# A change to a kernel

A Trainium2 kernel in raw Bass for eight cores. Each change is traced through the code before it is run; then its result is given, and at the end why.

## The inputs

From the reference program:

~~~python
kernel_name = 'mk_rec_standalone_d1_rec_r8_43b0fc'
~~~

The reference program's inputs, by name, type and shape, before any split over the cores:

~~~text
r_dense: float32 [2048, 13]
r_sparse_idx: int32 [2048, 26]
L0_rec_bias: float32 [1, 1]
L0_rec_emb_tables: float32 [26, 12500, 64]
L0_rec_lin_tables: float32 [26, 12500]
L0_rec_Wd: float32 [13, 64]
L0_rec_Wld: float32 [13, 1]
L0_rec_bld: float32 [1]
L0_rec_W1: float32 [1728, 1024]
L0_rec_W2: float32 [1024, 512]
L0_rec_W3: float32 [512, 256]
L0_rec_Wout: float32 [256, 1]
~~~

## The kernel

This version passes the check below.

~~~python
from contextlib import ExitStack
import concourse.bass as bass
from concourse import mybir
F32 = mybir.dt.float32
F32R = mybir.dt.float32r
I32 = mybir.dt.int32
BF16 = mybir.dt.bfloat16
ALU = mybir.AluOpType
ACT = mybir.ActivationFunctionType
AX = mybir.AxisListType
P = 128
CORES = 8
BATCH, FEATURES, VOCAB, DIM, ND = 2048 // CORES, 26, 12500, 64, 13
H1, H2, H3 = 1024, 512, 256
TILES = BATCH // P
ROW = DIM + 1
AUG = ND + 2
FPC = P // DIM
CHUNKS = FEATURES // FPC
PAIR = FPC * ROW
EMB = slice(1, 1 + P)
STEPS = TILES * CHUNKS
BANK = 512
HALVES = H1 // BANK
K2, K3 = H1 // P, H2 // P
PIECE = 2 * P
Q1, Q2 = H1 // PIECE, H2 // PIECE
XRING = 4
STAGES = 4
EARLY = 2
AHEAD = 4
S_SPACED, FILL = 2, 600
DEEP, PLACES = 2, 4
BLOCKS = [(0, 4), (4, 8), (8, 12), (12, 13)]
NB = len(BLOCKS)
PARTS = NB + 1
UNITS = CHUNKS + 1
DENSE_UNIT = 6
UNIT_OF = [c if c < DENSE_UNIT else c + 1 for c in range(CHUNKS)]
W1_PARTS = [(0, 1), (1, 2), (2, 4), (4, 6), (6, 8), (8, 10), (10, 12), (12, 14), (14, 16), (16, 18)]
PART_OF = [next(j for j, (u0, u1) in enumerate(W1_PARTS) if u0 <= u < u1) for u in range(UNITS + 4)]
DENSE_WITH = {8: 0, CHUNKS + 3: 1}
KPU = H1 // H2
ALL_UNITS = UNITS + K2 // KPU
W3_BEHIND = 18
SQUARES_WITH = {CHUNKS + 1: (0, 1), CHUNKS + 2: (2, 3)}
S_HIDDEN1 = CHUNKS
S_LAYER2 = CHUNKS + 1
S_FM = CHUNKS + 2
S_RELU2 = S_LAYER2 + K2
S_LAYER3 = S_RELU2 + 1
FM_SUM, FM_Y = 2, 4
def deepfm(nc, table, idx, dense_t, dense_w, w1, w2, w3, out):
    with ExitStack() as ctx:
        def sb(name, shape, dt):
            return ctx.enter_context(nc.sbuf_tensor(name, shape, dt))
        def sem(name):
            return ctx.enter_context(nc.semaphore(name))
        w1_hi, w1_lo = sb("w1_hi", [P, UNITS, H1], F32R), sb("w1_lo", [P, UNITS, H1], F32R)
        stage = sb("stage", [P, STAGES, H1], F32)
        w2_hi, w2_lo = sb("w2_hi", [P, K2, H2], F32R), sb("w2_lo", [P, K2, H2], F32R)
        w3_all = sb("w3_all", [P, (K3 + 1) * H3], F32)
        w3_sb = w3_all[:, 0:K3 * H3].rearrange("p (k n) -> p k n", n=H3)
        wo = w3_all[:, K3 * H3:]
        raw_idx = sb("raw_idx", [P, TILES, FEATURES], I32)
        feature = sb("feature", [P, TILES, FEATURES], I32)
        table_of = sb("table_of", [P, TILES, FEATURES], F32)
        held_idx = sb("held_idx", [P, TILES, FEATURES], F32)
        rows = sb("rows", [P, TILES, FEATURES], I32)
        emb = sb("emb", [P, TILES, CHUNKS, PAIR], F32)
        ident = sb("ident", [P, P], F32)
        fill = sb("fill", [P, FILL], F32)
        dense = sb("dense", [AUG, BATCH], F32)
        dw = sb("dw", [AUG, P + 1], F32)
        xd = sb("xd", [P, BATCH], F32R)
        x_hi, x_lo = sb("x_hi", [P, XRING, P], F32R), sb("x_lo", [P, XRING, P], F32R)
        hidden1 = sb("hidden1", [P, H1], F32)
        hidden2, products = hidden1[:, 0:H2], hidden1[:, H2:H2 + H3]
        h1_hi, h1_lo = sb("h1_hi", [P, K2, P], F32R), sb("h1_lo", [P, K2, P], F32R)
        h2_t = sb("h2_t", [P, K3, P], F32)
        junk = sb("junk", [P, BANK], BF16)
        part = sb("part", [P, PARTS + 1, PAIR], F32)
        sum_pair = sb("sum_pair", [P, PAIR], F32)
        sum_e = sb("sum_e", [P, DIM], F32)
        linear = sb("linear", [P, TILES], F32)
        sq_parts = sb("sq_parts", [P, TILES, PARTS], F32)
        sq = sb("sq", [P, TILES], F32)
        sum_sq = sb("sum_sq", [P, TILES], F32)
        shallow = sb("shallow", [P, TILES], F32)
        deep = sb("deep", [P, TILES], F32)
        y = sb("y", [P, TILES], F32)
        acc1 = ctx.enter_context(nc.psum_tensor("acc1", [P, TILES, HALVES, BANK], F32))
        late = ctx.enter_context(nc.psum_tensor("late", [P, 2, BANK], F32))
        acc2, acc3 = late[:, 0, :], late[:, 1, :]
        tp = ctx.enter_context(nc.psum_tensor("tp", [P, 2, BANK], F32))
        tpd = tp[:, 1, :]
        s_idx, s_dense = sem("idx_landed"), sem("dense_landed")
        s_w3 = sem("w3_landed")
        s_w1 = [sem(f"w1_landed{j}") for j in range(len(W1_PARTS))]
        s_feature, s_ident, s_zero = sem("feature_numbered"), sem("ident_ready"), sem("part_zeroed")
        s_fill = sem("scratch_filled")
        s_calc, s_rows = sem("rows_chain"), sem("rows_ready")
        s_chunk = [sem(f"chunk_landed{s}") for s in range(STEPS)]
        s_demb, s_xdhi, s_xdlo, s_dpart = (sem("dense_embedded"), sem("xd_hi_ready"), sem("xd_lo_ready"),
                                           sem("dense_sums_copied"))
        s_t, s_xhi, s_xlo, s_xused = sem("transposed"), sem("x_hi_ready"), sem("x_lo_ready"), sem("x_used")
        s_whp, s_whi, s_wlo = sem("w1_hi_in_psum"), sem("w_hi_ready"), sem("w_lo_ready")
        s_sq, s_sums, s_fm = sem("squares_done"), sem("block_sums"), sem("fm_chain")
        s_l1, s_r1a, s_r1v = sem("l1_done"), sem("relu1_act"), sem("relu1_dve")
        s_t1, s_h1hi, s_h1lo = sem("h1_transposed"), sem("h1_hi_ready"), sem("h1_lo_ready")
        s_l2, s_r2a, s_r2v = sem("l2_done"), sem("relu2_act"), sem("relu2_dve")
        s_t2, s_h2a, s_h2v = sem("h2_transposed"), sem("h2_copied_act"), sem("h2_copied_dve")
        s_shallow = sem("shallow_chain")
        s_l3, s_deep, s_y, s_out = sem("l3_done"), sem("deep_ready"), sem("y_ready"), sem("out_landed")
        def xt(s):
            at = s // 2 % (PLACES // 2) * P
            return tp[:, s % 2, at:at + P]
        def piece1_t(t, q):
            if t == 0:
                return acc1[:, 0, q // 2, (q % 2) * PIECE:(q % 2 + 1) * PIECE]
            return tp[:, q, 0:PIECE] if q < 2 else acc1[:, 0, q - 2, 0:PIECE]
        def piece2_t(t, r):
            return acc1[:, 0, r, 0:PIECE] if t == 0 else tp[:, r, 0:PIECE]
        def acc2_half(t, r):
            if t == 0:
                return acc2[:, r * PIECE:(r + 1) * PIECE]
            return (acc2 if r == 0 else acc3)[:, 0:PIECE]
        def acc3_of(t):
            return acc3[:, 0:H3] if t == 0 else acc1[:, 1, 0, 0:H3]
        def unit_parts(u):
            if u < UNITS:
                return w1_hi[:, u, :], w1_lo[:, u, :]
            k = (u - UNITS) * KPU
            return tuple(w[:, k:k + KPU, :].rearrange("p k n -> p (k n)") for w in (w2_hi, w2_lo))
        def rounded(u):
            banks = acc1[:, 1, :, :] if u % 2 == 0 else late[:, :, :]
            return banks.rearrange("p h n -> p (h n)")
        def square_count(t, b):
            return TILES + (NB + 1) * t + b + 1
        def step_done(s):
            t, c = divmod(s, CHUNKS)
            if c == CHUNKS - 1:
                return s_l1, HALVES * (t + 1)
            return s_xused, s - t + 1
        block = ctx.enter_context(nc.Block())
        @block.sync
        def _(sp):
            sp.dma_start(raw_idx[:, :, :], idx.rearrange("(p t) f -> p t f", t=TILES)).then_inc(s_idx, 16)
            for j, (u0, u1) in enumerate(W1_PARTS):
                if u1 > STAGES:
                    sp.wait_ge(s_whi, u1 - STAGES)
                    sp.wait_ge(s_wlo, u1 - STAGES)
                at = u0 % STAGES
                w, first = (w1, 0) if u0 < UNITS else (w2, UNITS)
                sp.dma_start(stage[:, at:at + u1 - u0, :], w[:, (u0 - first) * H1:(u1 - first) * H1].rearrange(
                    "p (u n) -> p u n", n=H1)).then_inc(s_w1[j], 16)
            sp.wait_ge(s_t, W3_BEHIND)
            sp.dma_start(w3_all[:, :], w3).then_inc(s_w3, 16)
            sp.wait_ge(s_y, TILES)
            sp.dma_start(out.rearrange("(p t) o -> p (t o)", t=TILES), y[:, :]).then_inc(s_out, 16)
            sp.wait_ge(s_out, 16)
        @block.gpsimd
        def _(pool):
            pool.iota(feature[:, :, :], pattern=[[0, TILES], [1, FEATURES]], base=0,
                      channel_multiplier=0).then_inc(s_feature, 1)
            pool.memset(ident[:, :], 0.0).then_inc(s_ident, 1)
            pool.wait_ge(s_ident, 1)
            pool.affine_select(out=ident[:, :], in_=ident[:, :], compare_op=ALU.not_equal, fill=1.0, base=0,
                               pattern=[[-1, P]], channel_multiplier=1).then_inc(s_ident, 1)
            pool.wait_ge(s_rows, 1)
            for s in range(STEPS):
                t, c = divmod(s, CHUNKS)
                if s >= AHEAD:
                    pool.wait_ge(s_t, s - AHEAD + 1)
                if s >= S_SPACED:
                    if s > S_SPACED:
                        pool.wait_ge(s_fill, s - S_SPACED)
                    pool.memset(fill[:, :], 0.0).then_inc(s_fill, 1)
                for f in range(FPC):
                    row = rows[:, t, FPC * c + f:FPC * c + f + 1]
                    pool.indirect_dma_start(
                        out=emb[:, t, c, f * ROW:(f + 1) * ROW], out_offset=None, in_=table[:, :],
                        in_offset=bass.IndirectOffsetOnAxis(ap=row, axis=0)).then_inc(s_chunk[s], 16)
        @block.scalar
        def _(act):
            act.dma_start(dw[:, :], dense_w).then_inc(s_dense, 16)
            act.dma_start(dense[:, :], dense_t).then_inc(s_dense, 16)
            def square(before, x, total):
                if before > 0:
                    act.wait_ge(s_sq, before)
                shape = junk[:, 0:x.free_size()]
                if len(x.shape) == 3:
                    shape = shape.rearrange("p (c d) -> p c d", d=x.shape[2])
                nc.scalar.activation(shape, x, ACT.Square, accum_out=total).then_inc(s_sq, 1)
            def dense_squares():
                act.wait_ge(s_dpart, 1)
                for t in range(TILES):
                    square(t, part[:, t * PARTS, ROW:ROW + DIM], sq_parts[:, t, NB:NB + 1])
            def x_step(s):
                act.wait_ge(s_t, s + 1)
                if s >= XRING:
                    act.wait_ge(*step_done(s - XRING))
                nc.scalar.activation(x_hi[:, s % XRING, :], xt(s), ACT.Copy).then_inc(s_xhi, 1)
            def split_weights(u):
                act.wait_ge(s_w1[PART_OF[u]], 16)
                if u >= 2:
                    act.wait_ge(s_wlo, u - 1)
                if u < UNITS:
                    nc.scalar.activation(rounded(u).bitcast(F32R), stage[:, u % STAGES, :],
                                         ACT.Copy).then_inc(s_whp, 1)
                nc.scalar.activation(unit_parts(u)[0], stage[:, u % STAGES, :], ACT.Copy).then_inc(s_whi, 1)
            def block_squares(t, b):
                c0, c1 = BLOCKS[b]
                for cc in range(c0, c1):
                    act.wait_ge(s_chunk[t * CHUNKS + cc], 16 * FPC)
                square(square_count(t, b) - 1, emb[:, t, c0:c1, EMB], sq_parts[:, t, b:b + 1])
            def relu1(t):
                act.wait_ge(s_l1, HALVES * t + 1)
                for q in range(Q1 // 2):
                    nc.scalar.activation(hidden1[:, q * PIECE:(q + 1) * PIECE],
                                         acc1[:, t, 0, q * PIECE:(q + 1) * PIECE], ACT.Relu).then_inc(s_r1a, 1)
            def split1(t):
                for q in range(Q1):
                    act.wait_ge(s_t1, Q1 * t + (q // 2 * 2 + 2 if t == 0 else q + 1))
                    nc.scalar.activation(h1_hi[:, 2 * q:2 * q + 2, :],
                                         piece1_t(t, q).rearrange("p (k n) -> p k n", n=P),
                                         ACT.Copy).then_inc(s_h1hi, 1)
            def relu2(t):
                act.wait_ge(s_l2, 1 if t == 0 else 2)
                nc.scalar.activation(hidden2[:, 0:PIECE], acc2_half(t, 0), ACT.Relu).then_inc(s_r2a, 1)
            def copy2(t):
                act.wait_ge(s_t2, Q2 * t + 1)
                nc.scalar.activation(h2_t[:, 0:2, :], piece2_t(t, 0).rearrange("p (k n) -> p k n", n=P),
                                     ACT.Copy).then_inc(s_h2a, 1)
            def sum_squares(t):
                act.wait_ge(s_fm, FM_SUM * t + 2)
                square(square_count(t, NB) - 1, sum_e[:, :], sum_sq[:, t:t + 1])
            act.wait_ge(s_demb, 1)
            nc.scalar.activation(xd[:, :], tpd[:, 0:BATCH], ACT.Copy).then_inc(s_xdhi, 1)
            split_weights(0)
            dense_squares()
            for u in range(1, EARLY):
                split_weights(u)
            for s in range(STEPS):
                x_step(s)
                if s == S_HIDDEN1 + 1:
                    relu1(0)
                    split1(0)
                if s == S_RELU2 + 1:
                    relu2(0)
                if s == S_RELU2 + 2:
                    copy2(0)
                if s + EARLY < ALL_UNITS:
                    split_weights(s + EARLY)
                for b in SQUARES_WITH.get(s, ()):
                    block_squares(0, b)
                for b, (c0, c1) in enumerate(BLOCKS):
                    if s == CHUNKS + c1 - 1:
                        block_squares(1, b)
                if s == S_FM:
                    sum_squares(0)
            relu1(1)
            split1(1)
            sum_squares(1)
            relu2(1)
            copy2(1)
        @block.vector
        def _(dve):
            def number_rows():
                nc.vector.scalar_tensor_tensor(table_of[:, :, :], raw_idx[:, :, :], 0.0, feature[:, :, :],
                                               ALU.is_lt, ALU.add).then_inc(s_calc, 1)
                nc.vector.tensor_scalar(held_idx[:, :, :], raw_idx[:, :, :], float(VOCAB - 1), float(-VOCAB), ALU.min,
                                        ALU.max).then_inc(s_calc, 1)
                dve.wait_ge(s_calc, 2)
                nc.vector.scalar_tensor_tensor(rows[:, :, :], table_of[:, :, :], float(VOCAB), held_idx[:, :, :],
                                               ALU.mult, ALU.add).then_inc(s_rows, 1)
            def rest(lo, whole, hi):
                return nc.vector.tensor_tensor(lo, whole, hi, ALU.subtract)
            def split_weights(u):
                hi, lo = unit_parts(u)
                if u < UNITS:
                    dve.wait_ge(s_whp, u + 1)
                else:
                    dve.wait_ge(s_whi, u + 1)
                rest(lo, stage[:, u % STAGES, :], rounded(u) if u < UNITS else hi.bitcast(F32)).then_inc(s_wlo, 1)
            def x_step(s):
                dve.wait_ge(s_xhi, s + 1)
                rest(x_lo[:, s % XRING, :], xt(s),
                     x_hi[:, s % XRING, :].bitcast(F32)).then_inc(s_xlo, 1)
            def block_sums(s):
                t, c = divmod(s, CHUNKS)
                for b, (c0, c1) in enumerate(BLOCKS):
                    if c == c1 - 1:
                        for cc in range(c0, c1):
                            dve.wait_ge(s_chunk[t * CHUNKS + cc], 16 * FPC)
                        if t > 0:
                            dve.wait_ge(s_fm, FM_SUM * t)
                        nc.vector.tensor_reduce(part[:, 1 + b, :], emb[:, t, c0:c1, :].rearrange("p c d -> p d c"),
                                                AX.X, ALU.add).then_inc(s_sums, 1)
            def relu1(t):
                dve.wait_ge(s_l1, HALVES * t + 2)
                for q in range(Q1 // 2, Q1):
                    at = (q - Q1 // 2) * PIECE
                    nc.vector.tensor_scalar_max(hidden1[:, q * PIECE:(q + 1) * PIECE],
                                                acc1[:, t, 1, at:at + PIECE], 0.0).then_inc(s_r1v, 1)
            def split1(t):
                for q in range(Q1):
                    dve.wait_ge(s_h1hi, Q1 * t + (q // 2 * 2 + 2 if t == 0 else q + 1))
                    rest(h1_lo[:, 2 * q:2 * q + 2, :], piece1_t(t, q).rearrange("p (k n) -> p k n", n=P),
                         h1_hi[:, 2 * q:2 * q + 2, :].bitcast(F32)).then_inc(s_h1lo, 1)
            def relu2(t):
                if t == 0:
                    dve.wait_ge(s_r2a, 1)
                else:
                    dve.wait_ge(s_l2, 3)
                nc.vector.tensor_scalar_max(hidden2[:, PIECE:2 * PIECE], acc2_half(t, 1), 0.0).then_inc(s_r2v, 1)
            def copy2(t):
                dve.wait_ge(s_t2, Q2 * t + 2)
                nc.vector.tensor_copy(h2_t[:, 2:4, :],
                                      piece2_t(t, 1).rearrange("p (k n) -> p k n", n=P)).then_inc(s_h2v, 1)
            def fm_sums(t):
                dve.wait_ge(s_sums, NB * (t + 1))
                dve.wait_ge(s_zero, 1)
                if t > 0:
                    dve.wait_ge(s_shallow, FM_Y * t)
                nc.vector.tensor_reduce(sum_pair[:, :], part[:, t:t + PARTS, :].rearrange("p n d -> p d n"),
                                        AX.X, ALU.add).then_inc(s_fm, 1)
                dve.wait_ge(s_fm, FM_SUM * t + 1)
                if t > 0:
                    dve.wait_ge(s_sq, square_count(0, NB))
                nc.vector.tensor_tensor(sum_e[:, :], sum_pair[:, 1:1 + DIM], sum_pair[:, ROW:ROW + DIM],
                                        ALU.add).then_inc(s_fm, 1)
            def fm_out(t):
                at = slice(t, t + 1)
                dve.wait_ge(s_sq, square_count(t, NB))
                nc.vector.tensor_reduce(sq[:, at], sq_parts[:, t, :], AX.X, ALU.add).then_inc(s_shallow, 1)
                nc.vector.tensor_tensor(linear[:, at], sum_pair[:, 0:1], sum_pair[:, PAIR - 1:PAIR],
                                        ALU.add).then_inc(s_shallow, 1)
                dve.wait_ge(s_shallow, FM_Y * t + 2)
                nc.vector.tensor_tensor(sq[:, at], sum_sq[:, at], sq[:, at], ALU.subtract).then_inc(s_shallow, 1)
                dve.wait_ge(s_shallow, FM_Y * t + 3)
                nc.vector.scalar_tensor_tensor(shallow[:, at], sq[:, at], 0.5, linear[:, at], ALU.mult,
                                               ALU.add).then_inc(s_shallow, 1)
            def layer4(t):
                dve.wait_ge(s_l3, t + 1)
                if t == 0:
                    dve.wait_ge(s_w3, 16)
                else:
                    dve.wait_ge(s_deep, t)
                nc.vector.scalar_tensor_tensor(products[:, :], acc3_of(t), 0.0, wo[:, :], ALU.max, ALU.mult,
                                               accum_out=deep[:, t:t + 1]).then_inc(s_deep, 1)
                dve.wait_ge(s_deep, t + 1)
                dve.wait_ge(s_shallow, FM_Y * (t + 1))
                nc.vector.tensor_tensor(y[:, t:t + 1], deep[:, t:t + 1], shallow[:, t:t + 1],
                                        ALU.add).then_inc(s_y, 1)
            nc.vector.memset(part[:, 0:PARTS + 1:PARTS, 0:ROW], 0.0).then_inc(s_zero, 1)
            dve.wait_ge(s_feature, 1)
            dve.wait_ge(s_idx, 16)
            number_rows()
            dve.wait_ge(s_xdhi, 1)
            lower = xd[DIM:P, :]
            rest(lower, tpd[DIM:P, 0:BATCH], lower.bitcast(F32)).then_inc(s_xdlo, 1)
            nc.vector.tensor_copy(
                part[:, 0:PARTS + 1:PARTS, ROW:PAIR],
                tpd[:, BATCH:BATCH + TILES * ROW].rearrange("p (t d) -> p t d", d=ROW)).then_inc(s_dpart, 1)
            for u in range(EARLY):
                split_weights(u)
            for s in range(STEPS):
                x_step(s)
                if s == S_HIDDEN1 + 1:
                    relu1(0)
                    split1(0)
                if s == S_RELU2 + 1:
                    relu2(0)
                if s == S_RELU2 + 2:
                    copy2(0)
                if s + EARLY < ALL_UNITS:
                    split_weights(s + EARLY)
                if s == S_LAYER3 + 2:
                    layer4(0)
                block_sums(s)
                if s == S_FM - 1:
                    fm_sums(0)
                if s == S_FM + 2:
                    fm_out(0)
            relu1(1)
            split1(1)
            fm_sums(1)
            fm_out(1)
            relu2(1)
            copy2(1)
            layer4(1)
        @block.tensor
        def _(pe):
            def embed_dense():
                pe.wait_ge(s_dense, 32)
                nc.tensor.matmul(tpd[:, 0:BATCH], dw[:, 0:P], dense[:, :], start=True, stop=True)
                for t in range(TILES):
                    at = BATCH + t * ROW
                    last = nc.tensor.matmul(tpd[:, at:at + ROW], dense[:, t * P:(t + 1) * P], dw[:, DIM:P + 1],
                                            start=True, stop=True)
                last.then_inc(s_demb, 1)
            def dense_products(t):
                if t == 0:
                    pe.wait_ge(s_xdlo, 1)
                    pe.wait_ge(s_whi, DENSE_UNIT + 1)
                    pe.wait_ge(s_wlo, DENSE_UNIT + 1)
                for w in (w1_hi, w1_lo):
                    for half in range(HALVES):
                        nc.tensor.matmul(acc1[:, t, half, :], xd[:, t * P:(t + 1) * P],
                                         w[:, DENSE_UNIT, half * BANK:(half + 1) * BANK], start=False, stop=False,
                                         skip_group_check=True)
            def transpose_chunk(s):
                t, c = divmod(s, CHUNKS)
                pe.wait_ge(s_chunk[s], 16 * FPC)
                if s == 1:
                    pe.wait_ge(s_xdlo, 1)
                    pe.wait_ge(s_dpart, 1)
                if s >= PLACES:
                    pe.wait_ge(s_xlo, s - PLACES + 1)
                nc.tensor.transpose(xt(s), emb[:, t, c, EMB], ident[:, :]).then_inc(s_t, 1)
            def chunk_product(s, x, w, half, start=False, stop=False):
                t, c = divmod(s, CHUNKS)
                return nc.tensor.matmul(acc1[:, t, half, :], x[:, s % XRING, :],
                                        w[:, UNIT_OF[c], half * BANK:(half + 1) * BANK],
                                        start=start, stop=stop, skip_group_check=True)
            def step(s):
                for half in range(HALVES):
                    chunk_product(s, x_hi, w1_hi, half, start=s % CHUNKS == 0)
                if s == 0:
                    transpose_chunk(1)
                if s < CHUNKS:
                    pe.wait_ge(s_wlo, UNIT_OF[s] + 1)
                for half in range(HALVES):
                    chunk_product(s, x_hi, w1_lo, half)
                pe.wait_ge(s_xlo, s + 1)
                for half in range(HALVES):
                    last = chunk_product(s, x_lo, w1_hi, half)
                last.then_inc(s_xused, 1)
                beside(s)
                if s + DEEP < STEPS:
                    transpose_chunk(s + DEEP)
            def last_step(s):
                if s < CHUNKS:
                    pe.wait_ge(s_wlo, UNIT_OF[s] + 1)
                for half in range(HALVES):
                    for w in (w1_hi, w1_lo):
                        chunk_product(s, x_hi, w, half)
                    if half == 0:
                        pe.wait_ge(s_xlo, s + 1)
                    chunk_product(s, x_lo, w1_hi, half, stop=True).then_inc(s_l1, 1)
                if s + DEEP < STEPS:
                    transpose_chunk(s + DEEP)
            def transpose1(t, q):
                if t == 0:
                    pe.wait_ge(s_r1a, Q1 // 2)
                    pe.wait_ge(s_r1v, Q1 // 2)
                elif q < Q1 // 2:
                    pe.wait_ge(s_r1a, Q1 // 2 * t + q + 1)
                else:
                    pe.wait_ge(s_r1v, Q1 // 2 * t + q - Q1 // 2 + 1)
                    pe.wait_ge(s_h2a, 1)
                    pe.wait_ge(s_h2v, 1)
                for k in range(2):
                    at = q * PIECE + k * P
                    last = nc.tensor.transpose(piece1_t(t, q)[:, k * P:(k + 1) * P], hidden1[:, at:at + P],
                                               ident[:, :])
                last.then_inc(s_t1, 1)
            def layer2_products(t, k, at, cols):
                pe.wait_ge(s_h1hi, Q1 * t + k // 2 + 1)
                if t == 0:
                    pe.wait_ge(s_wlo, UNITS + k // KPU + 1)
                for w in (w2_hi, w2_lo):
                    nc.tensor.matmul(at, h1_hi[:, k, :], w[:, k, cols], start=k == 0 and w is w2_hi, stop=False,
                                     skip_group_check=True)
                pe.wait_ge(s_h1lo, Q1 * t + k // 2 + 1)
                last = nc.tensor.matmul(at, h1_lo[:, k, :], w2_hi[:, k, cols], start=False, stop=k == K2 - 1,
                                        skip_group_check=True)
                if k == K2 - 1:
                    last.then_inc(s_l2, 1)
            def layer2_first(k):
                layer2_products(0, k, acc2[:, :], slice(0, H2))
            def layer2_second(r):
                for k in range(K2):
                    layer2_products(1, k, acc2_half(1, r), slice(r * PIECE, (r + 1) * PIECE))
            def transpose2(t, r):
                if r == 0:
                    pe.wait_ge(s_r2a, t + 1)
                else:
                    pe.wait_ge(s_r2v, t + 1)
                for k in range(2):
                    at = r * PIECE + k * P
                    last = nc.tensor.transpose(piece2_t(t, r)[:, k * P:(k + 1) * P], hidden2[:, at:at + P],
                                               ident[:, :])
                last.then_inc(s_t2, 1)
            def layer3(t, r):
                if r == 0:
                    pe.wait_ge(s_h2a, t + 1)
                else:
                    pe.wait_ge(s_h2v, t + 1)
                if t == 0 and r == 0:
                    pe.wait_ge(s_w3, 16)
                for k in (2 * r, 2 * r + 1):
                    last = nc.tensor.matmul(acc3_of(t), h2_t[:, k, :], w3_sb[:, k, :], start=k == 0,
                                            stop=k == K3 - 1)
                if r == Q2 - 1:
                    last.then_inc(s_l3, 1)
            def beside(s):
                if s == S_HIDDEN1:
                    for q in range(Q1):
                        transpose1(0, q)
                if S_LAYER2 <= s < S_LAYER2 + K2:
                    layer2_first(s - S_LAYER2)
                if s == S_RELU2:
                    for r in range(Q2):
                        transpose2(0, r)
                if s == S_LAYER3:
                    for r in range(Q2):
                        layer3(0, r)
            embed_dense()
            pe.wait_ge(s_ident, 2)
            transpose_chunk(0)
            for s in range(STEPS):
                pe.wait_ge(s_xhi, s + 1)
                if s < CHUNKS:
                    pe.wait_ge(s_whi, UNIT_OF[s] + 1)
                if s % CHUNKS == CHUNKS - 1:
                    last_step(s)
                else:
                    step(s)
                if s in DENSE_WITH:
                    dense_products(DENSE_WITH[s])
            for q in range(Q1):
                transpose1(1, q)
            pe.wait_ge(s_deep, 1)
            layer2_second(0)
            layer2_second(1)
            transpose2(1, 0)
            transpose2(1, 1)
            layer3(1, 0)
            layer3(1, 1)
def kernel(**inputs):
    import numpy as np
    import concourse.bacc as bacc
    from concourse.bass_utils import run_bass_kernel_spmd as run
    a = {k: np.asarray(v) for k, v in inputs.items()}
    emb, lin = a["L0_rec_emb_tables"], a["L0_rec_lin_tables"]
    table = np.empty((FEATURES, VOCAB, ROW), np.float32)
    table[0::2, :, 0], table[0::2, :, 1:] = lin[0::2], emb[0::2]
    table[1::2, :, :DIM], table[1::2, :, DIM] = emb[1::2], lin[1::2]
    table = table.reshape(-1, ROW)
    ones = np.ones((CORES * BATCH, AUG - ND), np.float32)
    x = np.concatenate([a["r_dense"], ones], axis=1).reshape(CORES, P, TILES, AUG)
    dense_t = x.transpose(0, 3, 2, 1).reshape(CORES, AUG, BATCH)
    dense_w = np.zeros((AUG, 2 * DIM + 1), np.float32)
    dense_w[:ND, 0:DIM] = a["L0_rec_Wd"]
    dense_w[:ND, DIM:2 * DIM] = a["L0_rec_Wd"]
    dense_w[:ND, 2 * DIM:] = a["L0_rec_Wld"]
    dense_w[ND, 2 * DIM] = a["L0_rec_bld"][0]
    dense_w[ND + 1, 2 * DIM] = a["L0_rec_bias"][0, 0]
    idx = a["r_sparse_idx"].reshape(CORES, BATCH, FEATURES)
    def by_partition(w):
        return np.concatenate(np.split(w, len(w) // P), axis=1)
    w1, w3 = a["L0_rec_W1"], by_partition(a["L0_rec_W3"])
    w3 = np.concatenate([w3, np.repeat(a["L0_rec_Wout"].reshape(1, H3), P, axis=0)], axis=1)
    at = DIM + DENSE_UNIT * P
    units = np.concatenate([w1[DIM:at], w1[0:DIM], w1[0:DIM], w1[at:]])
    shared = {"dense_w": dense_w, "w1": by_partition(units), "w2": by_partition(a["L0_rec_W2"]), "w3": w3}
    cores = [{k: np.ascontiguousarray(v) for k, v in
              {"table": table, "idx": idx[i], "dense_t": dense_t[i], **shared}.items()} for i in range(CORES)]
    nc = bacc.Bacc("TRN2", target_bir_lowering=False, num_devices=CORES)
    args = [nc.dram_tensor(k, v.shape, mybir.dt.from_np(v.dtype), kind="ExternalInput").ap()
            for k, v in cores[0].items()]
    out = nc.dram_tensor("y_out", (BATCH, 1), F32, kind="ExternalOutput").ap()
    deepfm(nc, *args, out)
    results = run(nc, cores, core_ids=list(range(CORES))).results
    return np.concatenate([r["y_out"] for r in results], axis=0)
~~~

## The check

Each version is built for the chip and then run in the instruction-level simulator with its race detector on. The run must end, and the outputs must be finite and agree with the reference within bounds. A version can fail by a data race, a semaphore race, a deadlock, NaN or inf, wrong values, a read of memory that it has not written, or a refusal by the build. The simulator fills memory that was never written with NaN and refuses most reads of bytes that still belong to an earlier tile. The race detector takes semaphore waits and drains, with what follows from them, as order. Queue order serves between TensorE's matmuls and transposes, except in the row-tile case below; on another engine it does not order a compute instruction's write after an earlier compute instruction's read, whatever the distance. It also counts as data races, when nothing orders them, two engines on one PSUM bank and 32-partition quadrant, reads included; two matmuls from different row tiles of one tiling mode into one bank and quadrant; and two Pool instructions in which different Q7 cores both read or both write the same 16 partitions, the cores being counted from each operand's start partition. A wait on an engine's compute instruction covers its earlier compute instructions. Most reads of SBUF or PSUM bytes last written under another tensor's name are refused, padding included.

## Change 1, to the kernel above

~~~diff
--- before.py
+++ after.py
@@ -29,7 +29,7 @@
 STAGES = 4
 EARLY = 2
 AHEAD = 4
-S_SPACED, FILL = 2, 600
+S_SPACED, FILL = 2, 330
 DEEP, PLACES = 2, 4
 BLOCKS = [(0, 4), (4, 8), (8, 12), (12, 13)]
 NB = len(BLOCKS)
@@ -76,6 +76,7 @@
         x_hi, x_lo = sb("x_hi", [P, XRING, P], F32R), sb("x_lo", [P, XRING, P], F32R)
         hidden1 = sb("hidden1", [P, H1], F32)
         hidden2, products = hidden1[:, 0:H2], hidden1[:, H2:H2 + H3]
+        y = hidden1[0:1, H2 + H3:H2 + H3 + BATCH]
         h1_hi, h1_lo = sb("h1_hi", [P, K2, P], F32R), sb("h1_lo", [P, K2, P], F32R)
         h2_t = sb("h2_t", [P, K3, P], F32)
         junk = sb("junk", [P, BANK], BF16)
@@ -88,7 +89,6 @@
         sum_sq = sb("sum_sq", [P, TILES], F32)
         shallow = sb("shallow", [P, TILES], F32)
         deep = sb("deep", [P, TILES], F32)
-        y = sb("y", [P, TILES], F32)
         acc1 = ctx.enter_context(nc.psum_tensor("acc1", [P, TILES, HALVES, BANK], F32))
         late = ctx.enter_context(nc.psum_tensor("late", [P, 2, BANK], F32))
         acc2, acc3 = late[:, 0, :], late[:, 1, :]
@@ -110,11 +110,13 @@
         s_t1, s_h1hi, s_h1lo = sem("h1_transposed"), sem("h1_hi_ready"), sem("h1_lo_ready")
         s_l2, s_r2a, s_r2v = sem("l2_done"), sem("relu2_act"), sem("relu2_dve")
         s_t2, s_h2a, s_h2v = sem("h2_transposed"), sem("h2_copied_act"), sem("h2_copied_dve")
-        s_shallow = sem("shallow_chain")
+        s_shallow, s_yrow = sem("shallow_chain"), sem("y_transposed")
         s_l3, s_deep, s_y, s_out = sem("l3_done"), sem("deep_ready"), sem("y_ready"), sem("out_landed")
         def xt(s):
             at = s // 2 % (PLACES // 2) * P
             return tp[:, s % 2, at:at + P]
+        def yrow(t):
+            return acc1[0:1, 1, 1, 0:P] if t == 0 else tp[0:1, 0, BANK - P:]
         def piece1_t(t, q):
             if t == 0:
                 return acc1[:, 0, q // 2, (q % 2) * PIECE:(q % 2 + 1) * PIECE]
@@ -157,7 +159,7 @@
             sp.wait_ge(s_t, W3_BEHIND)
             sp.dma_start(w3_all[:, :], w3).then_inc(s_w3, 16)
             sp.wait_ge(s_y, TILES)
-            sp.dma_start(out.rearrange("(p t) o -> p (t o)", t=TILES), y[:, :]).then_inc(s_out, 16)
+            sp.dma_start(out.rearrange("b o -> o b"), y[:, :]).then_inc(s_out, 16)
             sp.wait_ge(s_out, 16)
         @block.gpsimd
         def _(pool):
@@ -168,15 +170,17 @@
             pool.affine_select(out=ident[:, :], in_=ident[:, :], compare_op=ALU.not_equal, fill=1.0, base=0,
                                pattern=[[-1, P]], channel_multiplier=1).then_inc(s_ident, 1)
             pool.wait_ge(s_rows, 1)
+            fills = 0
             for s in range(STEPS):
                 t, c = divmod(s, CHUNKS)
                 if s >= AHEAD:
                     pool.wait_ge(s_t, s - AHEAD + 1)
-                if s >= S_SPACED:
-                    if s > S_SPACED:
-                        pool.wait_ge(s_fill, s - S_SPACED)
-                    pool.memset(fill[:, :], 0.0).then_inc(s_fill, 1)
                 for f in range(FPC):
+                    if s >= S_SPACED:
+                        if fills > 0:
+                            pool.wait_ge(s_fill, fills)
+                        pool.memset(fill[:, :], 0.0).then_inc(s_fill, 1)
+                        fills += 1
                     row = rows[:, t, FPC * c + f:FPC * c + f + 1]
                     pool.indirect_dma_start(
                         out=emb[:, t, c, f * ROW:(f + 1) * ROW], out_offset=None, in_=table[:, :],
@@ -299,6 +303,8 @@
                                                 AX.X, ALU.add).then_inc(s_sums, 1)
             def relu1(t):
                 dve.wait_ge(s_l1, HALVES * t + 2)
+                if t > 0:
+                    dve.wait_ge(s_deep, t)
                 for q in range(Q1 // 2, Q1):
                     at = (q - Q1 // 2) * PIECE
                     nc.vector.tensor_scalar_max(hidden1[:, q * PIECE:(q + 1) * PIECE],
@@ -349,10 +355,9 @@
                     dve.wait_ge(s_deep, t)
                 nc.vector.scalar_tensor_tensor(products[:, :], acc3_of(t), 0.0, wo[:, :], ALU.max, ALU.mult,
                                                accum_out=deep[:, t:t + 1]).then_inc(s_deep, 1)
-                dve.wait_ge(s_deep, t + 1)
-                dve.wait_ge(s_shallow, FM_Y * (t + 1))
-                nc.vector.tensor_tensor(y[:, t:t + 1], deep[:, t:t + 1], shallow[:, t:t + 1],
-                                        ALU.add).then_inc(s_y, 1)
+            def row_out(t):
+                dve.wait_ge(s_yrow, t + 1)
+                nc.vector.tensor_copy(y[:, t * P:(t + 1) * P], yrow(t)).then_inc(s_y, 1)
             nc.vector.memset(part[:, 0:PARTS + 1:PARTS, 0:ROW], 0.0).then_inc(s_zero, 1)
             dve.wait_ge(s_feature, 1)
             dve.wait_ge(s_idx, 16)
@@ -389,7 +394,9 @@
             fm_out(1)
             relu2(1)
             copy2(1)
+            row_out(0)
             layer4(1)
+            row_out(1)
         @block.tensor
         def _(pe):
             def embed_dense():
@@ -505,6 +512,15 @@
                                             stop=k == K3 - 1)
                 if r == Q2 - 1:
                     last.then_inc(s_l3, 1)
+            def y_row(t, part_of):
+                if part_of is shallow:
+                    pe.wait_ge(s_shallow, FM_Y * (t + 1))
+                else:
+                    pe.wait_ge(s_deep, t + 1)
+                last = nc.tensor.matmul(yrow(t), part_of[:, t:t + 1], ident[:, :],
+                                        start=part_of is shallow, stop=part_of is deep)
+                if part_of is deep:
+                    last.then_inc(s_yrow, 1)
             def beside(s):
                 if s == S_HIDDEN1:
                     for q in range(Q1):
@@ -536,9 +552,13 @@
             layer2_second(0)
             layer2_second(1)
             transpose2(1, 0)
+            y_row(0, shallow)
+            y_row(0, deep)
+            y_row(1, shallow)
             transpose2(1, 1)
             layer3(1, 0)
             layer3(1, 1)
+            y_row(1, deep)
 def kernel(**inputs):
     import numpy as np
     import concourse.bacc as bacc
@@ -550,15 +570,15 @@
     table[1::2, :, :DIM], table[1::2, :, DIM] = emb[1::2], lin[1::2]
     table = table.reshape(-1, ROW)
     ones = np.ones((CORES * BATCH, AUG - ND), np.float32)
-    x = np.concatenate([a["r_dense"], ones], axis=1).reshape(CORES, P, TILES, AUG)
-    dense_t = x.transpose(0, 3, 2, 1).reshape(CORES, AUG, BATCH)
+    x = np.concatenate([a["r_dense"], ones], axis=1).reshape(CORES, TILES, P, AUG)
+    dense_t = x.transpose(0, 3, 1, 2).reshape(CORES, AUG, BATCH)
     dense_w = np.zeros((AUG, 2 * DIM + 1), np.float32)
     dense_w[:ND, 0:DIM] = a["L0_rec_Wd"]
     dense_w[:ND, DIM:2 * DIM] = a["L0_rec_Wd"]
     dense_w[:ND, 2 * DIM:] = a["L0_rec_Wld"]
     dense_w[ND, 2 * DIM] = a["L0_rec_bld"][0]
     dense_w[ND + 1, 2 * DIM] = a["L0_rec_bias"][0, 0]
-    idx = a["r_sparse_idx"].reshape(CORES, BATCH, FEATURES)
+    idx = a["r_sparse_idx"].reshape(CORES, TILES, P, FEATURES).transpose(0, 2, 1, 3).reshape(CORES, BATCH, FEATURES)
     def by_partition(w):
         return np.concatenate(np.split(w, len(w) // P), axis=1)
     w1, w3 = a["L0_rec_W1"], by_partition(a["L0_rec_W3"])
~~~

### Trace

1. Diff in order.
 - `FILL` goes from 600 to 330; buffer `fill` shrinks.
 - `y` becomes `hidden1[0:1, 768:1024]`; the old `y` [P, 2] is dropped.
 - New semaphore `s_yrow`; new `yrow(t)`: t=0 is `acc1[0:1,1,1,0:128]`, t=1 is `tp[0:1,0,384:512]`.
 - The output DMA writes `out` as [1, 256].
 - Pool issues a fill memset before each gather, counted by `fills` on `s_fill`.
 - DVE `relu1(1)` gains a wait `s_deep >= 1`.
 - `layer4` loses its two waits and the add; `row_out(t)` copies `yrow(t)` to `y` and increments `s_y`.
 - PE gains `y_row(t, part_of)`, placed after `transpose2(1, 0)` and after `layer3(1, 1)`.
 - Host: the batch is split as (tile, partition) for `dense_t` and `idx`.

2. Space and fill. SBUF loses 270 × 4 = 1080 bytes in `fill` and 8 in `y`, so the total falls. On Pool, s=2, f=0 has fills=0 and no wait; f=1 waits `s_fill >= 1`; s=3, f=0 waits 2; the last memset, s=25, f=1, is number 48 and waits 47. Each memset waits for the one before it. `s_fill` has one incrementing instruction stream and only Pool waits on it, always for earlier increments. This closes.

3. Host layout. `idx` is loaded as `"(p t) f -> p t f"`, so DRAM row 2p+t must hold sample 128t+p. The reshape to (TILES, P, F) and transpose(0,2,1,3) gives exactly that. `dense_t` column t·128+p holds sample t·128+p, and PE slices `dense[:, t * P:(t + 1) * P]`. `y[:, t*P:(t+1)*P]` then holds samples in plain order, matching `"b o -> o b"`. The values agree.

4. Legality of the new operands. `nc.tensor.matmul(yrow(t), part_of[:, t:t + 1], ident[:, :])` has K=128, M=1, N=128, all fp32, with output [1,128] at partition 0 inside one bank. Multiplying by identity turns a column into a row, and start then stop adds shallow and deep. The copy from PSUM to SBUF by DVE is [1,128] to [1,128]. The DMA reads SBUF. All are legal.

5. Is `y` inside `hidden1` overwritten or read by others? Columns 768 to 1023 are written by `relu1` q=3 and read by `transpose1(·,3)`. For t=1 those reads precede `y_row(0, ·)` on PE, whose `s_yrow` increment `row_out(0)` awaits: `dve.wait_ge(s_yrow, t + 1)`. A wait on an engine's compute instruction covers its earlier compute instructions. `hidden2` is 0 to 511 and `products` 512 to 767, so they are disjoint from `y`. The output DMA waits `s_y >= 2`. The bytes keep the tensor name `hidden1`. This closes.

6. Removed lines in `layer4`. The dropped waits served only the add. `relu1(1)` rewrites columns 512 to 767 that `layer4(0)` wrote as `products`; the new `dve.wait_ge(s_deep, t)` orders that write. `y_row(0, deep)` waits `s_deep >= 1`, `y_row(1, deep)` waits 2. `shallow` is read after `s_shallow` 4 and 8, the last increments of `fm_out(0)` and `fm_out(1)`.

7. Can this lock up? PE at `y_row(1, shallow)` waits for `fm_out(1)`, which on DVE precedes `relu2(1)` and needs ACT's `sum_squares(1)`, before ACT's `relu2(1)`. Neither needs a later PE instruction. DVE's `row_out(0)` waits for `s_yrow` 1, which PE gives before `transpose2(1, 1)`; `copy2(1)` before it needs `s_t2 >= 4`, given by `transpose2(1, 1)`, which PE reaches because `relu2(1)` precedes. `layer4(1)` needs `s_l3` 2, then PE's last matmul needs `s_deep` 2. No cycle.

8. Bank of `yrow(0)`: acc1 tile 1, half 1. Its previous readers are DVE `relu1(1)`, covered by `s_r1v >= 4` in `transpose1(1, 3)`. The next user is `row_out(0)` after `s_yrow`. Between, `layer3(1)` writes half 0, another bank. Clean.

9. Bank of `yrow(1)`: `tp[:, 0, :]` is 512 fp32, one 2 KiB bank. `y_row(1, shallow)` writes columns 384 to 511 on partition 0, quadrant 0. Who else uses that bank around this time? PE's `transpose2(1, 0)` writes `tp[:, 0, 0:256]` and increments `s_t2` to 3. ACT's `copy2(1)` does `act.wait_ge(s_t2, Q2 * t + 1)`, i.e. 3, then reads `piece2_t(1, 0)` = `tp[:, 0, 0:256]` on all 128 partitions. So from that increment on, ACT may be reading bank 0, quadrant 0. Does PE wait for that read before writing the bank?

10. The waits on PE between are `s_shallow >= 4`, `s_deep >= 1` and `s_shallow >= 8`. The first two concern tile 0. The third is met by `fm_out(1)`, which depends on `sum_squares(1)`; ACT runs that before `relu2(1)` and `copy2(1)`, so it says nothing about `copy2(1)`. The wait that would cover it, `pe.wait_ge(s_h2a, t + 1)` = 2, stands in `layer3(1, 0)`, after `y_row(1, shallow)`. In the other direction ACT waits only for `transpose2(1, 0)`, not for the later matmul. Nothing orders the two. Different columns do not help: the Trainium skill's PSUM page says a TensorE write and a ScalarE read in one bank × quadrant collide even at disjoint columns, and that two such accesses must be guarded by bank × quadrant.

11. The remaining use of that bank: `y_row(1, deep)` comes after `s_h2a >= 2`, so it is ordered, and `row_out(1)` follows `s_yrow` 2. Accumulation holds too: between the shallow and deep matmuls of tile 1 only `tp` bank 1 and acc1 are written, so the bits set by the first stay set. Values would be right if the collision did nothing.

12. Weighing: hangs, layout, legality and the `y` alias close. The one fault is the unordered pair `y_row(1, shallow)` on PE and `copy2(1)` on ACT in `tp` bank 0, quadrant 0. It is missing order in the code itself, so a detector that goes by waits should report it on any schedule. The forecast is a data race by PSUM bank conflict.

Verdict before the run: it fails with a data race (chance of passing: 4 in 100).

### Result

The version failed with a data race.

~~~text
PsumBankConflict: PSUM bank conflict (core 0): Activation READ(tp) and the earlier PE WRITE(tp) both use PSUM bank 6, partitions 0-31, and nothing orders them: the earlier instruction is PE instruction #294 and engine Activation is only synchronized with PE instructions through #291.
Prior Instruction I-1307 :  PE Matmult wait:S[shallow_chain]>=8 out=[dt.float32@tp_set+384:[[1024, 1], [1, 128]]] in=[dt.float32@ident_set:[[128, 128], [1, 128]], dt.float32@shallow_set+1:[[2, 128], [1, 1]]] start_tensor_calc=True stop_tensor_calc=False tile_size=(128, 32) tile_position=(0, 0) 
Current Instruction I-591 : ACT Activation wait:S[h2_transposed]>=3 out=[dt.float32@h2_t_set:[[512, 128], [1, 256]]] in=[dt.float32@tp_set:[[1024, 128], [1, 256]], 0, 1, 0] func=ActivationFunctionType.Copy  update:S[h2_copied_act]++1
~~~

## Trying a fix

Steps 9 and 10 found this fault. PE #294, which waits for `shallow_chain` 8, is `y_row(1, shallow)` at `tp_set+384`. The Activation read is `copy2(1)`, released by `h2_transposed` 3, so it is ordered only through #291. The matmul has to follow the `s_h2a` wait in `layer3(1, 0)`.

~~~diff
--- before.py
+++ after.py
@@ -555,7 +555,7 @@
             y_row(0, shallow)
             y_row(0, deep)
-            y_row(1, shallow)
             transpose2(1, 1)
             layer3(1, 0)
+            y_row(1, shallow)
             layer3(1, 1)
             y_row(1, deep)
~~~

`layer3(1, 0)` waits for `s_h2a` 2, so the moved matmul follows the ACT read of `tp` bank 0. `row_out(1)` comes after `s_yrow` 2. No semaphore count and no space changes. `fm_out(1)` needs nothing from the moved part of PE, so no cycle appears. `layer3(1, 1)` writes another bank between the two matmuls of the row, so the accumulation holds. The remaining risk is a second fault in the aliased `y` or the new layout. Chance of passing: 91 in 100.

The patched version passed the check.

The run confirms that the moved matmul is ordered after `copy2(1)`; the patched version was not run on a chip. The patch cures the fault. The moved matmul can no longer run beside `copy2(1)`, nor beside DVE's `relu2(1)`, for which `transpose2(1, 1)` waits. Its `s_shallow` 8 wait adds no order for `layer3(1, 1)`: `transpose2(1, 1)` already waits for DVE's `relu2(1)`, which follows `fm_out(1)`. A wait for `s_h2a` 2 on PE before `y_row(1, shallow)` at its old place would order the pair as well.

## Why change 1 failed

The deciding rule, in the check's text and on the PSUM page, is bank × quadrant, not address. Before the change PE wrote nothing to `tp[:, 0, :]` after `transpose2(1, 0)`, so that matmul's increment of `s_t2` was all the order that `copy2(1)` needed.

A chip can be harmed: the PSUM page measures a TensorE write against a ScalarE read, disjoint columns included, as `PSUM_COLLISION` with wrong read data. Whether the two overlap in time was not run.

The trace in hindsight. Steps 9 and 10 decided it. Step 1's "a fill memset before each gather" is false: steps 0 and 1 of the loop get none, so 48 of the 52 gathers have one; step 2 of the trace counts the 48 memsets. Step 6's "served only the add" is false: the dropped `dve.wait_ge(s_deep, t + 1)` in `layer4(0)` also ordered the `products` write before `relu1(1)` rewrites columns 512 to 767; the new `s_deep` wait that the step quotes replaces it. The patched version keeps everything but the place of `y_row(1, shallow)` in PE's order, so the doubts on layout, the `y` alias and deadlock are settled for the check.

To carry over. When a matmul output is placed in free columns of a PSUM bank, list every other engine's read or write of that bank and quadrant that does not itself wait for the new matmul, and find the wait on PE before that matmul that covers each; a wait that comes only with a later matmul does not count.
